# Macaron transformer block with routed feed-forwards and latent causal attention

A Trainium2 kernel in raw Bass, and a series of changes to it. Each change is traced through the code, then its result is given.

`program_order` builds one list of events, `sched`, and every engine walks it in order, handling only the kinds that belong to it. Each operand of `passes` is split into a high and a low F32R part, so that it forms a product from three matmuls per contraction block in one PSUM bank. A build-time loop hands the eight PSUM banks to events, through rings such as "H", through `queue` or by a fixed number, keeps the latest holder of each bank in `users`, and stores the holders that an event displaces in `before`. TensorE waits on `freed(*user)` for each of those before its first matmul. Many other orders are semaphore counts taken from `nth`, the position of an event among those of its kind.

## The inputs

The reference program's inputs, by name, type and shape:

~~~text
L0_attn_hidden_states: float32 [8, 1024, 512]
L0_attn_Wq: float32 [512, 512]
L0_attn_Wk_down: float32 [64, 512]
L0_attn_Wv_down: float32 [64, 512]
L0_attn_q_to_latent: float32 [16, 32, 64]
L0_attn_v_up: float32 [16, 64, 32]
L0_attn_Wout: float32 [512, 512]
L0_ffn_w_router: float32 [512]
L0_ffn_w_block: float32 [512, 512]
~~~

## The kernel

This version passes the check below. Parts that the changes do not touch are left out, as marked.

~~~python
from contextlib import ExitStack
import concourse.bass as bass
from concourse import mybir
F32 = mybir.dt.float32
F32R = mybir.dt.float32r
BF16 = mybir.dt.bfloat16
ACT = mybir.ActivationFunctionType
ALU = mybir.AluOpType
AX_X = mybir.AxisListType.X
P = 128
BANK = 512
EPS = 1e-5
CAPACITY = 0.75
FAR = -1e30
B, T, E, L, DH = 8, 1024, 512, 64, 32
HD = E
NT, NK, NQ, HQ, NC = T // P, E // P, HD // P, P // DH, T // BANK
TC = NT // NC
KEEP = max(1, int(T * CAPACITY))
SCALE = float(L) ** -0.5
SLOTS = 4
class Once:
    def __init__(self, eng):
        self.eng, self.seen = eng, {}
    def wait_ge(self, sem, value):
        if value > self.seen.get(sem.num, 0):
            self.seen[sem.num] = value
            self.eng.wait_ge(sem, value)
def width(c, j):
    return BANK - max(0, P * j - BANK * c)
def diagonal(c, j):
    return j >= TC * c
def key_width(i, n):
    return min(BANK, P * (i + 1) - BANK * n)
SCORES = [[(1, 0)], [(1, 1)], [(1, 2)], [(1, 3)], [(1, 4)], [(1, 5), (1, 7)], [(1, 6), (0, 2)], [(0, 0)], [(0, 1), (0, 3)]]
MAXIMA = [[(7, 0)], [(6, 0)], [(5, 0)], [(4, 0)], [(7, 1)], [(6, 1), (4, 1)], [(5, 1), (1, 0)], [(3, 0)], [(2, 0), (0, 0)]]
ADDED = [[(1, 0)], [(1, 1)], [(1, 2)], [(1, 3)], [(1, 4)], [(1, 5), (1, 7)], [(1, 6)], [(0, 0), (0, 2)], [(0, 1), (0, 3)]]
UNITS = len(SCORES)
LAST = {1: 6, 0: 8}
LAST_TILE = {1: 6, 0: 3}
UNIT_OF = {seg: u for u, segs in enumerate(SCORES) for seg in segs}
def score_parts(u):
    at, out = 0, []
    for c, j in SCORES[u]:
        out.append((c, j, at, width(c, j)))
        at += width(c, j)
    assert at == BANK
    return out
def max_parts(u):
    at, out = 0, []
    for i, n in MAXIMA[u]:
        out.append((i, n, at, key_width(i, n)))
        at += key_width(i, n)
    assert at == BANK
    return out
def weave(main, extra, first, last):
    out, at = [], 0
    for n, chunk in enumerate(main):
        out += chunk
        upto = len(extra) * min(max(n + 1 - first, 0), last - first) // (last - first)
        while at < upto:
            out += extra[at]
            at += 1
    while at < len(extra):
        out += extra[at]
        at += 1
    return out
def program_order():
    def stats(s, b, i):
        return [("ST", s, b, i)]
    def scales(s, b, c):
        return [("VA", s, b, c), ("RS", s, b, c), ("NM", s, b, c)]
    def dot(f, b, i):
        return [("SD", f, b, i)] + ([("SM", f, b, i // TC)] if i % TC == TC - 1 else [])
    def layer(f, b, i):
        return [("F", f, b, i), ("G", f, b, i)]
    def summed(b, i):
        return [("CB", 0, b, i)] + stats(1, b, i)
    def opening():
        out = []
        for c in range(NC):
            for i in range(TC * c, TC * (c + 1)):
                out += stats(0, 0, i)
            out += scales(0, 0, c)
        out += [("NO", 0, 0, 0), ("NO", 0, 0, 1)]
        for i in range(NT):
            out += [("T", 0, 0, i)] + ([("NO", 0, 0, i + 2)] if i + 2 < NT else []) + dot(0, 0, i)
            out += [("WS", 0)] if i == TC else [("SC", 0, 0, 0)] if i == 5 else []
        out += [("SC", 0, 0, 1)]
        for i in range(TC):
            out += layer(0, 0, i) + [("RT", 0, 0, 2 * i), ("RT", 0, 0, 2 * i + 1)]
            out += [("WS", 1), ("WS", 2), ("WS", 3)] if i == 1 else []
        out += [("RF", 0, 0)] + [("GX", 0, 0, i) for i in range(NT)]
        out += layer(0, 0, 4) + layer(0, 0, 5) + summed(0, 0) + summed(0, 1)
        out += layer(0, 0, 6) + summed(0, 2) + summed(0, 3) + scales(1, 0, 0) + [("WS", 4)] + layer(0, 0, 7)
        out += [("NO", 1, 0, 0), ("NO", 1, 0, 1)]
        after = [summed(0, 4), summed(0, 5), summed(0, 6), summed(0, 7) + scales(1, 0, 1)]
        for i in range(TC):
            out += [("T", 1, 0, i)] + ([("NO", 1, 0, i + 2)] if i + 2 < TC else []) + after[i]
        out += [("LAT", 0, 0), ("XS", 0, 0), ("NO", 1, 0, 4), ("NO", 1, 0, 5), ("K", 0, 0, 0)]
        out += [("Q", 0, 0, 0), ("T", 1, 0, 4), ("NO", 1, 0, 6), ("T", 1, 0, 5), ("NO", 1, 0, 7)]
        out += [("Q", 0, 1, 0), ("T", 1, 0, 6), ("T", 1, 0, 7)] + maxima(0, 0, 7) + [("LAT", 0, 1), ("XS", 0, 1)]
        out += [("XL", 1, 0), ("XL", 1, 1), ("K", 0, 0, 1), ("Q", 0, 0, 1)]
        beside = [[("Q", 0, 1, 1)], [("K", 0, 1, 0), ("K", 0, 1, 1)], [("V", 0, 0), ("V", 0, 1)], [("Q", 0, 2, 0)],
                  [("Q", 0, 2, 1)], [("Q", 0, 3, 0)], [("Q", 0, 3, 1)], [("V", 0, 2), ("V", 0, 3), ("V", 0, 4)]]
        for u, rest in zip((0, 1, 2, 3, 4, 5, 6, 8), beside):
            out += maxima(0, 0, u) + rest + sum([gathered(0, 0, c) for c in range(NC) if LAST[c] == u], [])
            out += turned(0, 0, 1) if u == 8 else []
        out += [("V", 0, 5), ("V", 0, 6), ("V", 0, 7), ("K", 0, 2, 0), ("K", 0, 2, 1)] + turned(0, 0, 0)
        return out + [("K", 0, 3, 0), ("K", 0, 3, 1)]
    def project(b, left):
        out = [("G", 0, b, 0), ("G", 0, b, 1)]
        out += layer(0, b, 2) + layer(0, b, 3) + summed(b, 0) + summed(b, 1)
        out += layer(0, b, 4) + summed(b, 2) + summed(b, 3) + scales(1, b, 0)
        out += layer(0, b, 5) + summed(b, 4) + [("NO", 1, b, 0)]
        out += layer(0, b, 6) + summed(b, 5) + [("NO", 1, b, 1)] + layer(0, b, 7)
        after = [summed(b, 6), [], [], summed(b, 7) + scales(1, b, 1)]
        for i in range(TC):
            out += [("T", 1, b, i)] + ([("NO", 1, b, i + 2)] if i + 2 < TC else []) + left[i] + after[i]
        out += [("LAT", b, 0), ("XS", b, 0), ("NO", 1, b, 4), ("NO", 1, b, 5)]
        out += [("Q", b, 0, 0), ("Q", b, 1, 0), ("K", b, 0, 0), ("T", 1, b, 4), ("NO", 1, b, 6)]
        out += [("Q", b, 2, 0), ("T", 1, b, 5), ("NO", 1, b, 7), ("T", 1, b, 6)] + maxima(b, 0, 7)
        out += [("Q", b, 3, 0), ("T", 1, b, 7)] + maxima(b, 0, 8) + [("LAT", b, 1), ("XS", b, 1)]
        out += [("XR", b - 1, 0), ("XR", b - 1, 1)]
        splits = [[("HS", b - 1, g, c)] for c in range(NC) for g in range(NQ)]
        keys = [[("K", b, n // NC, n % NC)] for n in range(NT)]
        loads = [[("W2", b - 1, "o", g)] for g in range(NQ)]
        out += [("Q", b, 0, 1)] + loads[0] + keys[1] + [("V", b, 0)] + splits[0] + [("V", b, 1)] + splits[1]
        out += [("Q", b, 1, 1)] + loads[1] + maxima(b, 0, 0) + splits[2] + [("Q", b, 2, 1)] + loads[2] + maxima(b, 0, 1) + splits[3]
        out += keys[2] + [("V", b, 2), ("Q", b, 3, 1)] + loads[3] + maxima(b, 0, 2) + keys[3] + [("V", b, 3)] + splits[4]
        out += keys[4] + [("V", b, 4)] + splits[5] + maxima(b, 0, 3) + keys[5] + [("V", b, 5)] + splits[6]
        out += keys[6] + [("V", b, 6)] + splits[7] + maxima(b, 0, 4) + keys[7] + [("V", b, 7)]
        return out
    def maxima(b, g, u):
        return [("MX", b, g, u, 0), ("MX", b, g, u, 1)]
    def gathered(b, g, c):
        return [("MC", b, g, c)]
    def turned(b, g, c):
        return [("XT", b, g, c)]
    def attention(b):
        units = [(g, u) for g in range(NQ) for u in range(UNITS)]
        groups = [[] for _ in range(NQ)]
        def combined(n, p):
            g, u = units[n]
            if g + 1 < NQ:
                return [("S", b, g, u, p), ("MX", b, g + 1, u, 1 - p)]
            return [("S", b, g, u, 0), ("S", b, g, u, 1)] if p == 0 else []
        def closes(n):
            g, u = units[n]
            return [(b, g + 1, c) for c in range(NC) if LAST[c] == u] if g + 1 < NQ else []
        def mask(n):
            g, u = units[n]
            return [("AM", b, g, c, j) for c, j in SCORES[u] if diagonal(c, j)]
        def added(n, add):
            g, u = units[n]
            return [(add, b, g, c, j) for c, j in ADDED[u]]
        def then(n, kind):
            g, u = units[n]
            return [(kind, b, g, c) for c in range(NC) if LAST[c] == u]
        def values(n):
            return added(n, "PV") + then(n, "AC")
        def sums(n):
            return added(n, "DEN") + then(n, "HT")
# ... lines 164 to 171 left out
    def back(b):
        def more(kind, *rest):
            return kind(b + 1, 0, *rest)
        def turn(i):
            return [("T", 2, b, i)] + ([("NO", 2, b, i + 2)] if i + 2 < NT else [])
        def added(i):
            return [("O", b, i)] + stats(2, b, i)
        out = added(0) + added(1) + more(maxima, 5) + added(2) + added(3) + scales(2, b, 0)
        out += added(4) + [("NO", 2, b, 0), ("NO", 2, b, 1)] + more(maxima, 6) + added(5) + turn(0)
        out += added(6) + more(gathered, 1) + turn(1) + added(7) + more(gathered, 0) + more(turned, 1)
        out += [("VA", 2, b, 1), ("RS", 2, b, 1)] + turn(2)[:1] + dot(1, b, 0) + [("NM", 2, b, 1)] + more(turned, 0)
        out += ([("W2", b + 2, "q", 0)] if b + 2 < B else [])
        out += layer(1, b, 0) + turn(3)[:1] + [("NO", 2, b, 4), ("NO", 2, b, 5)] + dot(1, b, 1) + dot(1, b, 2)
        out += layer(1, b, 1) + turn(4) + dot(1, b, 3) + turn(5) + dot(1, b, 4) + turn(6) + [("SC", 1, b, 0)] + turn(7) + dot(1, b, 5)
        out += layer(1, b, 2) + dot(1, b, 6) + dot(1, b, 7) + layer(1, b, 3) + [("SC", 1, b, 1)]
        out += layer(1, b, 4) + [("RT", 1, b, 0), ("RT", 1, b, 1)] + layer(1, b, 5)
        return out
    def closing(b, left):
        out = left[0] + [("HS", b, NQ - 1, 1)] + left[1] + left[2] + left[3] + [("HS", b, NQ - 1, 0)]
        def added(i):
            return [("O", b, i)] + stats(2, b, i)
        def turn(i):
            after = (i + 2) % NT
            return [("T", 2, b, i)] + ([("NO", 2, b, after)] if i % TC < 2 else [])
        for i in range(TC, NT):
            out += added(i)
        out += scales(2, b, 1) + [("NO", 2, b, 4), ("NO", 2, b, 5)] + added(0) + added(1) + turn(4)
        out += added(2) + turn(5) + dot(1, b, 4) + added(3) + turn(6) + dot(1, b, 5) + scales(2, b, 0) + turn(7) + dot(1, b, 6)
        out += dot(1, b, 7) + [("NO", 2, b, 0), ("NO", 2, b, 1)] + layer(1, b, 4) + [("SC", 1, b, 1)]
        out += dot(1, b, 0) + dot(1, b, 1) + dot(1, b, 2) + dot(1, b, 3) + turn(0)
        out += turn(1) + layer(1, b, 5) + [("SC", 1, b, 0)] + turn(2) + turn(3)
# ... lines 203 to 210 left out
    def ending(b):
        out = [[("RF", 1, b)] + [("GX", 1, b, i) for i in range(NT)]] + [[("CB", 1, b, i)] for i in range(NT)]
        out[TC] += [("OUT", b, 0)]
        out[-1] += [("OUT", b, 1)]
        return out
    sched = [("XL", 0, 0), ("XL", 0, 1)] + opening()
    for b in range(B):
        groups, left = attention(b)
        if b > 0:
# ... lines 220 to 223 left out
            tail = ending(b - 1)
            tail.append([("XL", b + 1, c) for c in range(NC)] if b + 1 < B else [("XR", b, c) for c in range(NC)])
            groups[0] = [weave(groups[0], tail, 3, len(groups[0]) // 2 + 3)]
        if b + 1 < B:
            ahead = [[e] for c in range(NC) for i in range(TC * c, TC * (c + 1))
                     for e in stats(0, b + 1, i) + (scales(0, b + 1, c) if i % TC == TC - 1 else [])]
            groups[1] = [weave(groups[1], ahead, 0, len(groups[1]))]
            groups[2] += [[("NO", 0, b + 1, 0), ("NO", 0, b + 1, 1)]]
            chunks = groups[3]
            for u in range(NT):
                chunks[2 * u] += [("T", 0, b + 1, u)]
                chunks[2 * u + 1] += [("NO", 0, b + 1, u + 2)] if u + 2 < NT else []
            for i in range(NT):
                chunks[i // 2] += dot(0, b + 1, i)
                chunks[6 + i] += [("RT", 0, b + 1, i)]
            chunks[3] += [("SC", 0, b + 1, 0)]
            chunks[5] += [("SC", 0, b + 1, 1)]
            chunks[14] += [("RF", 0, b + 1)] + [("GX", 0, b + 1, i) for i in range(NT)]
            chunks[15] += [("F", 0, b + 1, 0)]
            chunks[17] += [("F", 0, b + 1, 1)]
        else:
            for n, (g, c) in enumerate((g, 1 - c) for g in range(NQ - 1) for c in range(NC)):
                groups[NQ - 1][2 * n + 5] += [("HS", b, g, c)]
        sched += sum(sum(groups, []), [])
        if b + 1 < B:
            sched += project(b + 1, left) + back(b)
        else:
            sched += closing(b, left)
    beside, taken = {}, set()
    for e, after in zip(sched, sched[1:]):
        if e not in taken and e[0] in ("S", "MX") and after[0] in ("S", "MX") and (e[0] != after[0] or e[:4] == after[:4]):
            beside[e] = after
            taken.add(after)
    return sched, beside
def macaron(nc, x, w_q, w_lat, w_qk, w_vu, w_out, w_router, w_block, scratch_q, scratch_o, spill_x, out):
    sched, beside = program_order()
    assert len(set(sched)) == len(sched)
    nth, counts = {}, {}
    for e in sched:
        counts[e[0]] = nth[e] = counts.get(e[0], 0) + 1
    x1_nth, load_nth = {}, {}
    for e in sched:
        if e[0] in ("O", "CB"):
            x1_nth[e] = len(x1_nth) + 1
        if e[0] in ("XL", "XR"):
            load_nth[e] = 1 + sum(1 for o in load_nth if o[2] == e[2])
    steps = [e[1:4] for e in sched if e[0] == "S" and e[4] == 0]
    step_nth = {e: n for n, e in enumerate(steps)}
    beside_of = {m: e for e, m in beside.items()}
    ahead_of = {e: ("S", *e[1:4], 1) for e in beside if e[0] == "S" and e[4] == 0 and beside[e][0] == "MX"}
    begun = set(ahead_of.values())
    banks, users, ring = {}, {}, {}
    before = {}
    def take(kind, first, size, count):
        ring[kind] = ring.get(kind, 0) + count
        return [first + n % size for n in range(ring[kind] - count, ring[kind])]
    queue = list(range(6))
    def from_queue(count):
        own = queue[:count]
        del queue[:count]
        return own
    def used_by(one):
        for place, n in enumerate(banks[one]):
            users[n] = (one, place)
    def earlier_users(own):
        return [users[n] for n in own if n in users]
    for e in sched:
        k = e[0]
        if e in beside_of:
            continue
        if k == "S":
            one = beside[e]
            if e in begun:
                banks[one] = from_queue(2)
                before[one] = earlier_users(banks[one])
                used_by(one)
            else:
                own = from_queue(4)
                banks[e], banks[one] = own[0::2], own[1::2]
                before[e] = earlier_users(own)
                used_by(e)
                used_by(one)
            freeing = [banks[m][place] for place in range(2) for m in (e, one)]
            if e in ahead_of:
                second = ahead_of[e]
                banks[second] = from_queue(2)
                before[second] = earlier_users(banks[second])
                used_by(second)
            queue.extend(freeing)
            continue
        if k == "XT" and e[2] > 0 or k in ("T", "SC", "F") and e[1] == 0 and e[2] > 0 and (k != "F" or e[3] < 2):
            banks[e] = from_queue(1)
            before[e] = earlier_users(banks[e])
            used_by(e)
            queue.extend(banks[e])
            continue
        if k == "MX":
            early = e[2] == 0 and (e[3] not in (5, 6) or e[1] == 0)
            own = take("H", 0, 8, 4) if early else take("N", 0, 4, 4)
            banks[e], banks[beside[e]] = own[1::2], own[0::2]
        elif k == "XT":
            own = banks[e] = take("N", 0, 4, 1)
        elif k in ("PV", "DEN"):
            own = banks[e] = [6 + (k == "DEN")]
        elif (k in ("T", "SC", "F") and e[1] == 0) or (k == "T" and e[1] == 1 and e[3] < TC):
            own = banks[e] = take("G", 0, 6, 1)
        elif (k == "T" and e[1] == 1) or k in ("LAT", "Q", "K", "V"):
            own = banks[e] = take("H", 0, 8, 1)
        elif k == "F" and e[3] >= 6 and e[2] + 1 < B:
            own = banks[e] = [e[3]]
        elif k in ("T", "SC", "F", "O"):
            own = banks[e] = take("B", 4, 4, 1)
        else:
            continue
        if k in ("PV", "DEN") and e[4] > 0:
            continue
        before[e] = [users[n] for n in own if n in users]
        for one in (e, beside.get(e)):
            if one:
                for place, n in enumerate(banks[one]):
                    users[n] = (one, place)
    with ExitStack() as ctx:
        top = [-(-nc.sbuf_base // 32) * 32]
        def over(name, offset, shape, dt=F32):
            return nc.alloc_sbuf_tensor_at(name=name, shape=shape, dtype=dt, offset=offset)
        def sb(name, shape, dt=F32):
            size = 2 if dt == BF16 else 4
            for n in shape[1:]:
                size *= n
            offset = top[0]
            top[0] += -(-size // 32) * 32
            assert top[0] <= nc.sbuf_usable_end, (name, top[0], nc.sbuf_usable_end)
            return over(name, offset, shape, dt)
        def sem(name):
            return ctx.enter_context(nc.semaphore(name))
        x1 = sb("x1", [P, NT, E])
        wb_h, wb_l = sb("wb_h", [P, NK, E], F32R), sb("wb_l", [P, NK, E], F32R)
        w2_h, w2_l = sb("w2_h", [P, NK, E], F32R), sb("w2_l", [P, NK, E], F32R)
        wlat_h, wlat_l = sb("wlat_h", [P, NK, P], F32R), sb("wlat_l", [P, NK, P], F32R)
        wkv_h, wkv_l = sb("wkv_h", [P, HD], F32R), sb("wkv_l", [P, HD], F32R)
        wr = sb("wr", [P, E])
        region = [top[0] + 32768 * n for n in range(3)]
        top[0] += 3 * 32768
# ... lines 367 to 370 left out
        prs = [over(f"pr{n}", region[n], [P, SLOTS, HQ, BANK]) for n in range(3)]
        raw_b, raw_o, raw_q = (over(f"raw_{w}", region[0] + 8192 * n, [P, NK, E]) for n, w in enumerate("boq"))
        raw_lat = over("raw_lat", region[0] + 24576, [P, NK, P])
        raw_kv = over("raw_kv", region[0] + 26624, [P, HD])
# ... lines 375 to 381 left out
        srow, junk = sb("srow", [P, T]), sb("junk", [P, 2, T], BF16)
        lat_h, lat_l = over("lat_h", row_at, [P, T], F32R), over("lat_l", row_at + 4096, [P, T], F32R)
        rden = sb("rden", [P, BANK])
        rc = sb("rc", [P, BANK // DH, 1])
# ... lines 386 to 399 left out
        psum = ctx.enter_context(nc.psum_tensor("psum", [P, 8 * BANK], F32))
        def bank(e, place=0):
            return psum[:, BANK * banks[e][place]:BANK * (banks[e][place] + 1)]
# ... lines 403 to 415 left out
        q_done, qh_ready, ql_ready = sem("q_done"), sem("qh_ready"), sem("ql_ready")
        k_done, kh_ready, kl_ready = sem("k_done"), sem("kh_ready"), sem("kl_ready")
        v_done, v_ready = sem("v_done"), sem("v_ready")
        mx_done, mx_free, max_ready = sem("mx_done"), sem("mx_free"), sem("max_ready")
        s_done, exp_ready, mask_ready = sem("s_done"), sem("exp_ready"), sem("mask_ready")
        pv_done, ac_ready, den_done, den_free = sem("pv_done"), sem("ac_ready"), sem("den_done"), sem("den_free")
        xt_done, xt_free = sem("xt_done"), sem("xt_free")
        heads_ready, hsh_ready, hsl_ready, o_done = sem("heads_ready"), sem("hsh_ready"), sem("hsl_ready"), sem("o_done")
        def freed(e, place):
            k = e[0]
            if k == "S":
                return exp_ready, 2 * (nth[e] - 1) + place + 1
            if k == "MX":
                return mx_free, 2 * (nth[e] - 1) + place + 1
            if k == "PV":
                return ac_ready, nth["AC", *e[1:4]]
            if k == "DEN":
                return den_free, nth["HT", *e[1:4]]
            if k == "O":
                return x1_ready, x1_nth[e]
            if k == "F":
                return gelu_ready, nth["G", *e[1:]]
            sems = {"T": tl_ready, "SC": srow_ready, "LAT": latl_ready, "Q": ql_ready, "K": kl_ready,
                    "V": v_ready, "XT": xt_free}
            return sems[k], nth[e]
        def act_of(f, b, i):
            if f == 0:
                return nt_act[(b + 2) % 3][:, i, :, :]
            return act_b[:, i, :].rearrange("p (k t) -> p k t", k=NK)
        def nt_of(s, b):
            n = b % 3 if s == 2 else (b + 2) % 3
            return nt_h[n], nt_l[n]
        def heads_of(g, c):
            return ht[:, g, c * BANK:(c + 1) * BANK].rearrange("p (i t) -> p i t", t=P)
        def qk_of(b, g):
            return parts[(b + g // 2) % 3][4 * (g % 2):4 * (g % 2) + 4]
        def pr_of(b, g, u):
            return prs[(b + 2) % 3][:, (0, 2, 1, 3)[step_nth[b, g, u] % SLOTS], :, :]
        def exps_of(b, g, c, j):
            at, w = next((at, w) for *seg, at, w in score_parts(UNIT_OF[c, j]) if seg == [c, j])
            return pr_of(b, g, UNIT_OF[c, j])[:, :, at:at + w], w
# ... lines 457 to 461 left out
        def _(eng):
            sp = Once(eng)
            def rows(half):
                return slice(half * BANK, (half + 1) * BANK)
            raws = [(raw_b, w_block), (raw_lat, w_lat), (raw_kv, None), (raw_o, w_out), (raw_q, w_q)]
            for e in sched:
                k = e[0]
                if k == "XL":
                    b, c = e[1:]
                    if b == 1:
                        sp.wait_ge(x_sp[c], 16)
                        sp.wait_ge(no_ready, nth["NO", 1, 0, TC * c + TC - 1])
                    elif b > 1:
                        sp.wait_ge(x_out[c], 16 * (b - 1))
# ... lines 476 to 497 left out
                elif k == "XR":
                    b, c = e[1:]
                    if b + 1 < B:
                        sp.wait_ge(x_sp[c], 16 * (b + 2))
                        sp.wait_ge(no_ready, nth["NO", 1, b + 1, TC * c + TC - 1])
                    else:
                        sp.wait_ge(x_out[c], 16 * b)
# ... lines 505 to 539 left out
        def _(eng):
# ... lines 541 to 555 left out
            for e in sched:
# ... lines 557 to 563 left out
                elif k == "GX":
                    f, b, i = e[1:]
                    pool.wait_ge(route_ready, nth["RF", f, b])
                    pool.wait_ge(no_ready, nth["NO", 2 * f, b, i])
                    nc.gpsimd.tensor_scalar(x1[:, i, :], x1[:, i, :], gain[:, f, i:i + 1], shift[:, f, i:i + 1],
                                            ALU.mult, ALU.add).then_inc(gx_ready, 1)
# ... lines 570 to 583 left out
        def _(eng):
            act = Once(eng)
            def copy(dst, src):
                return nc.scalar.activation(dst, src, ACT.Copy)
# ... lines 588 to 590 left out
            for e in sched:
# ... lines 592 to 614 left out
                elif k == "SC":
                    f, b, c = e[1:]
                    latents = b + 1 if f and b + 1 < B else b if f else b - 1
                    if latents >= 0:
                        act.wait_ge(v_done, nth["V", latents, NT - 1])
                        act.wait_ge(k_done, nth["K", latents, NQ - 1, NC - 1])
                    if f or b:
                        act.wait_ge(route_ready, nth["RF", f, b] - 1)
# ... lines 623 to 631 left out
                elif k == "LAT":
                    b, c = e[1:]
                    act.wait_ge(lat_done, nth[e])
                    act.wait_ge(route_ready, nth["RF", 0, b])
                    copy(lat_h[:, c * BANK:(c + 1) * BANK], bank(e)).then_inc(lath_ready, 1)
                elif k == "Q":
                    b, g, c = e[1:]
# ... lines 639 to 642 left out
                elif k == "K":
                    b, g, c = e[1:]
                    act.wait_ge(k_done, nth[e])
                    copy(qk_of(b, g)[2][:, c * BANK:(c + 1) * BANK], bank(e)).then_inc(kh_ready, 1)
                elif k == "V":
                    act.wait_ge(v_done, nth[e])
                    copy(v_sb[:, e[2], :], bank(e)).then_inc(v_ready, 1)
                elif k == "HS":
# ... lines 651 to 658 left out
                elif k == "S":
# ... lines 660 to 662 left out
                    if n >= SLOTS:
                        was = steps[n - SLOTS]
                        act.wait_ge(den_done, max(nth["DEN", *was[0:2], *seg] for seg in SCORES[was[2]]))
                    if g == 0 and u in (0, 2) and b:
                        act.wait_ge(f_done, nth["F", 1, b - 1, TC - 1 if u == 0 else NT - 1])
                    for place in range(2):
# ... lines 669 to 677 left out
        def _(eng):
            pe = Once(eng)
            pe.wait_ge(consts, 7)
            pe.wait_ge(minus_ready, 1)
            def passes(o, a, b, n, a_cols, b_cols):
                terms = [(a[0], b[0]), (a[0], b[1]), (a[1], b[0])]
                for k in range(n):
                    for t, (lhs, rhs) in enumerate(terms):
                        m = eng.matmul(o, a_cols(lhs, k), b_cols(rhs, k), start=(k == 0 and t == 0),
                                       stop=(k == n - 1 and t == 2))
                return m
            def scores_pass(e, n, place, t):
# ... lines 690 to 695 left out
                if t < 3:
                    eng.matmul(o, (k_h, k_h, k_l)[t][own, P * j:P * (j + 1)], (q_h, q_l, q_h)[t][own, queries],
                               start=(t == 0 and at == 0), stop=False, skip_group_check=True)
                else:
                    m = eng.matmul(o, minus[row_at:row_at + 1, :].broadcast_to([1, P]), mrow[row_at:row_at + 1, queries],
                                   start=False, stop=True, skip_group_check=True)
                    if place == 1 and at + w == BANK:
                        m.then_inc(s_done, 1)
            def maxima_pass(e, n, place, t):
                b, g, u, p = e[1:]
                i, block, at, w = max_parts(u)[n]
                q_h, q_l, k_h, k_l = qk_of(b, g)
                own = slice(DH * (2 * p + place), DH * (2 * p + place + 1))
                m = eng.matmul(bank(e, place)[:, at:at + w], (q_h, q_h, q_l)[t][own, P * i:P * (i + 1)],
                               (k_h, k_l, k_h)[t][own, BANK * block:BANK * block + w], start=(t == 0 and at == 0),
                               stop=(t == 2), skip_group_check=True)
                if t == 2 and place == 1 and at + w == BANK:
                    m.then_inc(mx_done, 1)
            for e in sched:
                k = e[0]
                for user in before.get(e, ()):
                    pe.wait_ge(*freed(*user))
                if k == "T":
                    s, b, i = e[1:]
                    pe.wait_ge(no_ready, nth["NO", s, b, i])
                    slot = nth["NO", s, b, i] % 2
                    for n in range(NK):
                        m = eng.transpose(bank(e)[:, n * P:(n + 1) * P], norm[:, slot, n * P:(n + 1) * P], ident[:])
                    m.then_inc(t_done, 1)
                elif k == "SC":
                    f, b, c = e[1:]
                    pe.wait_ge(scol_ready, nth["SM", f, b, c])
                    for n in range(TC):
                        m = eng.transpose(bank(e)[:, n * P:(n + 1) * P], scol[:, TC * c + n:TC * c + n + 1].broadcast_to([P, P]),
                                          ident[:])
                    m.then_inc(sc_done, 1)
                elif k == "F":
                    f, b, i = e[1:]
                    pe.wait_ge(split, 2)
                    pe.wait_ge(tl_ready, nth["T", 2 * f, b, i])
                    passes(bank(e), nt_of(2 * f, b), (wb_h, wb_l), NK, lambda t, n: t[:, i, n, :],
                           lambda w, n: w[:, n, :]).then_inc(f_done, 1)
                elif k == "LAT":
                    b, c = e[1:]
                    pe.wait_ge(split, 4)
                    pe.wait_ge(tl_ready, nth["T", 1, b, TC * (c + 1) - 1])
                    passes(bank(e), (wlat_h, wlat_l), nt_of(1, b), NK, lambda w, n: w[:, n, :],
                           lambda t, n: t[:, TC * c:TC * (c + 1), n, :]).then_inc(lat_done, 1)
                elif k == "Q":
                    b, g, c = e[1:]
                    pe.wait_ge(split, 10)
                    if b >= 2:
                        pe.wait_ge(w2_in, w2_nth["W2", b, "q", 0])
                    pe.wait_ge(tl_ready, nth["T", 1, b, TC * (c + 1) - 1])
                    passes(bank(e), (w2_h, w2_l), nt_of(1, b), NK, lambda w, n: w[:, n, P * g:P * (g + 1)],
                           lambda t, n: t[:, TC * c:TC * (c + 1), n, :]).then_inc(q_done, 1)
                elif k == "K":
                    b, g, c = e[1:]
                    pe.wait_ge(split, 6)
                    pe.wait_ge(latl_ready, nth["LAT", b, c])
                    passes(bank(e), (wkv_h, wkv_l), (lat_h, lat_l), 1, lambda w, n: w[0:L, P * g:P * (g + 1)],
                           lambda t, n: t[0:L, c * BANK:(c + 1) * BANK]).then_inc(k_done, 1)
                elif k == "V":
                    b, i = e[1:]
                    pe.wait_ge(latl_ready, nth["LAT", b, i // TC])
                    passes(bank(e), (lat_h, lat_l), (wkv_h, wkv_l), 1, lambda t, n: t[L:P, P * i:P * (i + 1)],
                           lambda w, n: w[L:P, :]).then_inc(v_done, 1)
                elif k in ("S", "MX") and e not in beside_of:
                    pair = (e, beside[e])
                    for kind, b, g, u, p in pair:
                        if kind == "S":
                            for c, j in SCORES[u]:
                                pe.wait_ge(row[c], 16 * (NQ * b + g + 1))
                        else:
                            for i, n in MAXIMA[u]:
                                pe.wait_ge(kl_ready, nth["K", b, g, n])
                                pe.wait_ge(ql_ready, nth["Q", b, g, i // TC])
                    if e in begun:
                        for user in before[beside[e]]:
                            pe.wait_ge(*freed(*user))
                    for t in range(3 if e in begun else 4):
                        if t == 3 and e in ahead_of:
                            for user in before[ahead_of[e]]:
                                pe.wait_ge(*freed(*user))
                        for n in range(len(SCORES[e[3]])):
                            for m in pair:
                                for place in range(2):
                                    if m[0] == "S":
                                        scores_pass(m, n, place, t + (m in begun))
                                    elif t < 3:
                                        maxima_pass(m, n, place, t)
                                    elif e in ahead_of:
                                        scores_pass(ahead_of[e], n, place, 0)
                elif k == "XT":
                    b, g, c = e[1:]
                    pe.wait_ge(max_ready, nth["MC", b, g, c])
                    eng.transpose(bank(e)[0:HQ * TC, 0:P], mx[:, c, :, :].rearrange("p h i -> p (h i)"), ident[:]
                                  ).then_inc(xt_done, 1)
                elif k == "PV":
                    b, g, c, j = e[1:]
                    own, w = exps_of(b, g, c, j)
                    pe.wait_ge(exp_ready, 2 * nth["S", b, g, UNIT_OF[c, j], 1])
                    if diagonal(c, j):
                        pe.wait_ge(mask_ready, nth["AM", b, g, c, j])
                    pe.wait_ge(v_ready, nth["V", b, NT - 1])
                    for h in range(HQ):
                        m = eng.matmul(bank(e)[h * DH:(h + 1) * DH, BANK - w:BANK], v_sb[:, j, P * g + DH * h:P * g + DH * (h + 1)],
# ... lines 803 to 811 left out
                elif k == "O":
                    b, i = e[1:]
                    pe.wait_ge(w2_in, w2_nth["W2", min(b, B - 2), "o", NQ - 1])
                    pe.wait_ge(hsl_ready, nth["HS", b, NQ - 1, i // TC])
                    passes(bank(e), nt_of(2, b), (w2_h, w2_l), NK, lambda t, n: t[:, i, n, :],
                           lambda w, n: w[:, n, :]).then_inc(o_done, 1)
        @block.vector
        def _(eng):
            dve = Once(eng)
            count, junked = [0], [0, 0]
            def step(ins):
                count[0] += 1
                ins.then_inc(dve_step, 1)
                return count[0]
            def settled():
                dve.wait_ge(dve_step, count[0])
            lows = [(wb_l, raw_b, wb_h), (wlat_l, raw_lat, wlat_h), (wkv_l, raw_kv, wkv_h),
                    (w2_l, raw_o, w2_h), (w2_l, raw_q, w2_h)]
            dve.wait_ge(consts, 7)
            for e in sched:
                k = e[0]
                if k == "WS":
# ... lines 834 to 837 left out
                elif k == "ST":
                    s, b, i = e[1:]
                    if s == 0:
                        dve.wait_ge(x_in[i // TC], 16 * load_nth["XL", b, i // TC])
                    else:
                        dve.wait_ge(x1_ready, x1_nth[("CB", 0, b, i) if s == 1 else ("O", b, i)])
# ... lines 844 to 864 left out
                elif k == "SD":
# ... lines 866 to 869 left out
                    if latents >= 0:
                        dve.wait_ge(v_done, nth["V", latents, NT - 1])
                        dve.wait_ge(k_done, nth["K", latents, NQ - 1, NC - 1])
                    step(nc.vector.scalar_tensor_tensor(out=junk[:, 0, 0:E], in0=x1[:, i, :], scalar=mv[:, i, 0:1], in1=wr[:],
                                                        op0=ALU.subtract, op1=ALU.mult, accum_out=dots[:, i:i + 1]))
# ... lines 875 to 912 left out
                elif k == "LAT":
                    b, c = e[1:]
                    cols = slice(c * BANK, (c + 1) * BANK)
                    dve.wait_ge(lath_ready, nth[e])
                    nc.vector.tensor_tensor(lat_l[:, cols], bank(e), lat_h[:, cols].bitcast(F32), ALU.subtract).then_inc(latl_ready, 1)
                elif k == "Q":
                    b, g, c = e[1:]
# ... lines 920 to 977 left out
def kernel(**inputs):
# ... lines 979 to 996 left out
    aps = {name: nc.dram_tensor(f"{name}_dram", a.shape, F32, kind="ExternalInput").ap() for name, a in arrays.items()}
    shapes = {"scratch_q": (2, P, NK, E), "scratch_o": (2, P, NK, E), "spill_x": (2, T, E)}
    kept = [nc.dram_tensor(name, shape, F32, kind="Internal").ap() for name, shape in shapes.items()]
    result = nc.dram_tensor("out_dram", x.shape, F32, kind="ExternalOutput").ap()
# ... lines 1001 to 1004 left out
~~~

## The check

Each version is built for the chip and then run in the instruction-level simulator with its race detector on. The run must end, and the outputs must be finite and agree with the reference within bounds. A version can fail by a data race (a PSUM bank conflict among them), a semaphore race, a deadlock, NaN or inf, wrong values, a read of memory that it has not written, or a refusal by the build. The simulator fills memory that was never written with NaN and refuses most reads of bytes that still belong to an earlier tile.

## Change 1, to the kernel above

~~~diff
--- before.py
+++ after.py
@@ -125,7 +125,7 @@
         splits = [[("HS", b - 1, g, c)] for c in range(NC) for g in range(NQ)]
         keys = [[("K", b, n // NC, n % NC)] for n in range(NT)]
         loads = [[("W2", b - 1, "o", g)] for g in range(NQ)]
-        out += [("Q", b, 0, 1)] + loads[0] + keys[1] + [("V", b, 0)] + splits[0] + [("V", b, 1)] + splits[1]
+        out += [("Q", b, 0, 1)] + loads[0] + keys[1] + [("V", b, 1)] + splits[0] + splits[1]
         out += [("Q", b, 1, 1)] + loads[1] + maxima(b, 0, 0) + splits[2] + [("Q", b, 2, 1)] + loads[2] + maxima(b, 0, 1) + splits[3]
         out += keys[2] + [("V", b, 2), ("Q", b, 3, 1)] + loads[3] + maxima(b, 0, 2) + keys[3] + [("V", b, 3)] + splits[4]
         out += keys[4] + [("V", b, 4)] + splits[5] + maxima(b, 0, 3) + keys[5] + [("V", b, 5)] + splits[6]
~~~

The change removes `("V", b, 0)` from the schedule that `project` builds and places `("V", b, 1)` directly after `keys[1]`. Two things are to be checked: whether `v_sb[:, 0, :]` holds batch `b`'s values when PV reads tile `j = 0`, and whether the banks taken from the "H" ring and the counts in `nth` stay consistent with one V fewer per later batch.

`copy(v_sb[:, e[2], :], bank(e))` indexes `v_sb` by tile alone, so all batches share one slot per tile. `assert len(set(sched)) == len(sched)` allows each event once, so the removed `("V", b, 0)` was the only writer of tile 0 in batches 1 to 7. The remaining V events of such a batch fill tiles 1 to 7. `PV` reads `v_sb[:, j, ...]` for `j = 0` in `(1, 0)` and `(0, 0)` of `ADDED`. `width(1, 0)` and `width(0, 0)` are both 512, so all 1024 queries use tile 0. Its contents are still those of batch 0.

The bank loop and `nth` both run over the shortened `sched`. The "H" ring moves on seven times for V instead of eight, and `users` and `before` follow. `nth["V", b, NT - 1]` becomes 15 for batch 1, which is 8 plus 7, and seven copies bring `v_ready` to exactly that. The wait in `PV` passes, with nothing to reveal the missing tile. From batch 1 on, the weights of keys 0 to 127 multiply batch 0's values, and the output is wrong.

Verdict: it gives wrong values.

Result: the version gave wrong values.

~~~text
output 0 (8, 1024, 512): relative error 1.289e-01 (under 2e-2 is asked for); farthest at (3, 0, 163): 0.6645440459251404 for 7.425272464752197
~~~

## Change 2, to the kernel above

~~~diff
--- before.py
+++ after.py
@@ -97,17 +97,17 @@
         after = [summed(0, 4), summed(0, 5), summed(0, 6), summed(0, 7) + scales(1, 0, 1)]
         for i in range(TC):
             out += [("T", 1, 0, i)] + ([("NO", 1, 0, i + 2)] if i + 2 < TC else []) + after[i]
-        out += [("LAT", 0, 0), ("XS", 0, 0), ("NO", 1, 0, 4), ("NO", 1, 0, 5), ("K", 0, 0, 0)]
+        out += [("LAT", 0, 0), ("XS", 0, 0), ("NO", 1, 0, 4), ("NO", 1, 0, 5), ("K", 0, 0, 0), ("V", 0, 0)]
         out += [("Q", 0, 0, 0), ("T", 1, 0, 4), ("NO", 1, 0, 6), ("T", 1, 0, 5), ("NO", 1, 0, 7)]
         out += [("Q", 0, 1, 0), ("T", 1, 0, 6), ("T", 1, 0, 7)] + maxima(0, 0, 7) + [("LAT", 0, 1), ("XS", 0, 1)]
-        out += [("XL", 1, 0), ("XL", 1, 1), ("K", 0, 0, 1), ("Q", 0, 0, 1)]
-        beside = [[("Q", 0, 1, 1)], [("K", 0, 1, 0), ("K", 0, 1, 1)], [("V", 0, 0), ("V", 0, 1)], [("Q", 0, 2, 0)],
-                  [("Q", 0, 2, 1)], [("Q", 0, 3, 0)], [("Q", 0, 3, 1)], [("V", 0, 2), ("V", 0, 3), ("V", 0, 4)]]
+        out += [("XL", 1, 0), ("XL", 1, 1), ("K", 0, 0, 1), ("V", 0, 1), ("Q", 0, 0, 1)]
+        beside = [[("Q", 0, 1, 1)], [("K", 0, 1, 0), ("V", 0, 2)], [("K", 0, 1, 1), ("V", 0, 3)], [("Q", 0, 2, 0)],
+                  [("Q", 0, 2, 1)], [("Q", 0, 3, 0)], [("Q", 0, 3, 1)], [("K", 0, 2, 0), ("V", 0, 4), ("K", 0, 2, 1), ("V", 0, 5)]]
         for u, rest in zip((0, 1, 2, 3, 4, 5, 6, 8), beside):
             out += maxima(0, 0, u) + rest + sum([gathered(0, 0, c) for c in range(NC) if LAST[c] == u], [])
             out += turned(0, 0, 1) if u == 8 else []
-        out += [("V", 0, 5), ("V", 0, 6), ("V", 0, 7), ("K", 0, 2, 0), ("K", 0, 2, 1)] + turned(0, 0, 0)
-        return out + [("K", 0, 3, 0), ("K", 0, 3, 1)]
+        out += [("K", 0, 3, 0), ("V", 0, 6)] + turned(0, 0, 0)
+        return out + [("K", 0, 3, 1), ("V", 0, 7)]
     def project(b, left):
         out = [("G", 0, b, 0), ("G", 0, b, 1)]
         out += layer(0, b, 2) + layer(0, b, 3) + summed(b, 0) + summed(b, 1)
@@ -118,14 +118,14 @@
         for i in range(TC):
             out += [("T", 1, b, i)] + ([("NO", 1, b, i + 2)] if i + 2 < TC else []) + left[i] + after[i]
         out += [("LAT", b, 0), ("XS", b, 0), ("NO", 1, b, 4), ("NO", 1, b, 5)]
-        out += [("Q", b, 0, 0), ("Q", b, 1, 0), ("K", b, 0, 0), ("T", 1, b, 4), ("NO", 1, b, 6)]
+        out += [("Q", b, 0, 0), ("Q", b, 1, 0), ("K", b, 0, 0), ("V", b, 0), ("T", 1, b, 4), ("NO", 1, b, 6)]
         out += [("Q", b, 2, 0), ("T", 1, b, 5), ("NO", 1, b, 7), ("T", 1, b, 6)] + maxima(b, 0, 7)
         out += [("Q", b, 3, 0), ("T", 1, b, 7)] + maxima(b, 0, 8) + [("LAT", b, 1), ("XS", b, 1)]
         out += [("XR", b - 1, 0), ("XR", b - 1, 1)]
         splits = [[("HS", b - 1, g, c)] for c in range(NC) for g in range(NQ)]
         keys = [[("K", b, n // NC, n % NC)] for n in range(NT)]
         loads = [[("W2", b - 1, "o", g)] for g in range(NQ)]
-        out += [("Q", b, 0, 1)] + loads[0] + keys[1] + [("V", b, 0)] + splits[0] + [("V", b, 1)] + splits[1]
+        out += [("Q", b, 0, 1)] + loads[0] + keys[1] + [("V", b, 1)] + splits[0] + splits[1]
         out += [("Q", b, 1, 1)] + loads[1] + maxima(b, 0, 0) + splits[2] + [("Q", b, 2, 1)] + loads[2] + maxima(b, 0, 1) + splits[3]
         out += keys[2] + [("V", b, 2), ("Q", b, 3, 1)] + loads[3] + maxima(b, 0, 2) + keys[3] + [("V", b, 3)] + splits[4]
         out += keys[4] + [("V", b, 4)] + splits[5] + maxima(b, 0, 3) + keys[5] + [("V", b, 5)] + splits[6]
@@ -254,6 +254,10 @@
         if e not in taken and e[0] in ("S", "MX") and after[0] in ("S", "MX") and (e[0] != after[0] or e[:4] == after[:4]):
             beside[e] = after
             taken.add(after)
+    for e, after in zip(sched, sched[1:]):
+        if e[0] == "K":
+            assert after[0] == "V"
+            beside[e] = after
     return sched, beside
 def macaron(nc, x, w_q, w_lat, w_qk, w_vu, w_out, w_router, w_block, scratch_q, scratch_o, spill_x, out):
     sched, beside = program_order()
@@ -289,7 +293,7 @@
         return [users[n] for n in own if n in users]
     for e in sched:
         k = e[0]
-        if e in beside_of:
+        if e in beside_of and k != "V":
             continue
         if k == "S":
             one = beside[e]
@@ -339,7 +343,7 @@
             continue
         before[e] = [users[n] for n in own if n in users]
         for one in (e, beside.get(e)):
-            if one:
+            if one and (one == e or one[0] != "V"):
                 for place, n in enumerate(banks[one]):
                     users[n] = (one, place)
     with ExitStack() as ctx:
@@ -753,13 +757,19 @@
                     b, g, c = e[1:]
                     pe.wait_ge(split, 6)
                     pe.wait_ge(latl_ready, nth["LAT", b, c])
-                    passes(bank(e), (wkv_h, wkv_l), (lat_h, lat_l), 1, lambda w, n: w[0:L, P * g:P * (g + 1)],
-                           lambda t, n: t[0:L, c * BANK:(c + 1) * BANK]).then_inc(k_done, 1)
-                elif k == "V":
-                    b, i = e[1:]
+                    v = beside[e]
+                    i = v[2]
                     pe.wait_ge(latl_ready, nth["LAT", b, i // TC])
-                    passes(bank(e), (lat_h, lat_l), (wkv_h, wkv_l), 1, lambda t, n: t[L:P, P * i:P * (i + 1)],
-                           lambda w, n: w[L:P, :]).then_inc(v_done, 1)
+                    for user in before[v]:
+                        pe.wait_ge(*freed(*user))
+                    for t, (w, l) in enumerate([(wkv_h, lat_h), (wkv_h, lat_l), (wkv_l, lat_h)]):
+                        m = eng.matmul(bank(e), w[0:L, P * g:P * (g + 1)], l[0:L, c * BANK:(c + 1) * BANK],
+                                       start=(t == 0), stop=(t == 2))
+                        if t == 2:
+                            m.then_inc(k_done, 1)
+                        m = eng.matmul(bank(v), l[L:P, P * i:P * (i + 1)], w[L:P, :], start=(t == 0), stop=(t == 2))
+                        if t == 2:
+                            m.then_inc(v_done, 1)
                 elif k in ("S", "MX") and e not in beside_of:
                     pair = (e, beside[e])
                     for kind, b, g, u, p in pair:
~~~

The change schedules each V directly after a K, pairs them in `beside`, and issues their matmuls alternately in the K branch. Two things are to be checked: whether the paired K and V accumulate in different banks, each released by its `before` users before its first matmul, and whether every V's half of `lat_h` and `lat_l` is ready, under `latl_ready`, at its new place.

Each K and the V behind it take one bank each from `take("H", 0, 8, 1)`, hence neighbours: `("K", 0, 0, 0)` gets bank 1, `("V", 0, 0)` bank 2. `if e in beside_of and k != "V":` lets V reach its own turn, where `one == e` records it; `MX` unit 7, which takes banks 1 to 4 next, therefore awaits `v_ready`. K's displaced users are awaited at the loop head and V's by `for user in before[v]:`, ahead of all six matmuls. The Trainium skill's page "PSUM — Partial Sum Buffer" states that a group's first matmul clears flags only in its own bank, so the two alternating groups keep their sums.

V reads `l[L:P, P * i:P * (i + 1)]`, which lies in half `i // TC`, and the branch awaits `nth["LAT", b, i // TC]` besides K's half. VectorE raises `latl_ready` after `lath_ready`, so both parts are written. Tiles 0 to 3 of batch 0 need only `("LAT", 0, 0)`, and `("V", 0, 4)` follows `("LAT", 0, 1)`. In `project`, `("V", b, 0)` follows `("LAT", b, 0)` and all other tiles follow `("LAT", b, 1)`. Both waits name earlier events. `project` places all of `left` ahead of `("LAT", b, 0)`, so TensorE has issued every `PV` of batch `b - 1` before `("V", b, 0)`, and ScalarE's copy into `v_sb` awaits `v_done`, which follows them.

Verdict: it passes the check.

Result: the version passed the check.

## Change 3, on top of change 2

~~~diff
--- before.py
+++ after.py
@@ -757,19 +757,13 @@
                     b, g, c = e[1:]
                     pe.wait_ge(split, 6)
                     pe.wait_ge(latl_ready, nth["LAT", b, c])
-                    v = beside[e]
-                    i = v[2]
+                    passes(bank(e), (wkv_h, wkv_l), (lat_h, lat_l), 1, lambda w, n: w[0:L, P * g:P * (g + 1)],
+                           lambda t, n: t[0:L, c * BANK:(c + 1) * BANK]).then_inc(k_done, 1)
+                elif k == "V":
+                    b, i = e[1:]
                     pe.wait_ge(latl_ready, nth["LAT", b, i // TC])
-                    for user in before[v]:
-                        pe.wait_ge(*freed(*user))
-                    for t, (w, l) in enumerate([(wkv_h, lat_h), (wkv_h, lat_l), (wkv_l, lat_h)]):
-                        m = eng.matmul(bank(e), w[0:L, P * g:P * (g + 1)], l[0:L, c * BANK:(c + 1) * BANK],
-                                       start=(t == 0), stop=(t == 2))
-                        if t == 2:
-                            m.then_inc(k_done, 1)
-                        m = eng.matmul(bank(v), l[L:P, P * i:P * (i + 1)], w[L:P, :], start=(t == 0), stop=(t == 2))
-                        if t == 2:
-                            m.then_inc(v_done, 1)
+                    passes(bank(e), (lat_h, lat_l), (wkv_h, wkv_l), 1, lambda t, n: t[L:P, P * i:P * (i + 1)],
+                           lambda w, n: w[L:P, :]).then_inc(v_done, 1)
                 elif k in ("S", "MX") and e not in beside_of:
                     pair = (e, beside[e])
                     for kind, b, g, u, p in pair:
~~~

The change issues each K and each V again as a separate `passes` group in its own branch, keeping the paired order and the `beside` entries. Two things are to be checked: whether every V still reaches its branch once and waits there for its `before` users and `latl_ready`, and whether `k_done` and `v_done` still rise in the order that `nth` counts.

`assert len(set(sched)) == len(sched)` makes every V a single event, and the PE loop tests `elif k == "V":` without consulting `beside_of`; only the `S`/`MX` branch does that. The bank loop gives V its own turn through `k != "V"`, so `before[e]` exists for it. The loop head awaits that list: `("V", 0, 0)` takes bank 2, last held by `("T", 1, 0, 2)`, so the wait is `tl_ready` 11. The branch adds `latl_ready` at `nth["LAT", b, i // TC]`, the half that `P * i:P * (i + 1)` reads. The `wkv` parts are covered because the K just ahead has awaited `split` 6 on the same queue.

With `n` of 1, `passes` issues three matmuls and returns the last, which carries the increment. One K adds 1 to `k_done` and one V adds 1 to `v_done`, in the order of `sched`, the order that `nth` counts. ScalarE waits for exactly `nth[e]` in both of its branches. A batch has eight of each, ending in `("K", b, 3, 1)` and `("V", b, 7)`, the two counts that `SC` and `SD` await.

Verdict: it passes the check.

Result: the version passed the check.

## Change 4, on top of change 2

~~~diff
--- before.py
+++ after.py
@@ -343,7 +343,7 @@
             continue
         before[e] = [users[n] for n in own if n in users]
         for one in (e, beside.get(e)):
-            if one and (one == e or one[0] != "V"):
+            if one and one[0] != "V":
                 for place, n in enumerate(banks[one]):
                     users[n] = (one, place)
     with ExitStack() as ctx:
~~~

The change alters the condition on recording bank holders so that a V is no longer entered in `users`, even when the loop handles the V itself. Two things are to be checked: whether the next matmul into a V's bank starts only after the copy into `v_sb`, and whether `before[v]`, awaited ahead of the interleaved matmuls, names the last event that held that bank.

`("V", 0, 2)` takes bank 3, behind `("K", 0, 1, 0)` in bank 2. ScalarE reads bank 3 in the copy into `v_sb`, which raises `v_ready`. `MX` unit 2 then takes banks 4 to 7, the next K and V banks 0 and 1, and `MX` unit 3 banks 2 to 5. Unit 3's first matmul writes `own[1]`, bank 3. Its `before` list gives `kl_ready` 3 for bank 2, `mx_free` 15 for bank 4 and 13 for bank 5. For bank 3 `users` still names unit 0, p=1, place 1, the fourth `MX`, which is `mx_free` 8. `MAXIMA[3]` adds `("K", 0, 0, 0)` and `("Q", 0, 0, 1)`, both ahead of this V; `kl_ready` 3 concerns the K ahead of it. The list holds no `v_ready`.

When this V took bank 3, unit 0 really was its last holder, so `before[v]` protects V's own start. The missing entry hurts the event after it. TensorE can write bank 3 during ScalarE's read, and the Trainium skill's page "PSUM — Partial Sum Buffer" says that the hardware does not arbitrate such a pair.

Verdict: it fails with a data race.

Result: the version failed with a data race.

~~~text
PsumBankConflict: PSUM bank conflict (core 0): PE WRITE(psum) and the earlier Activation READ(psum) both use PSUM bank 3, partitions 0-31, and nothing orders them: the earlier instruction is Activation instruction #60 and engine PE is only synchronized with Activation instructions through #59. Two engines may not access one 2048-byte PSUM bank within the same 32-partition quadrant at the same time, reads included and whether or not their bytes overlap (here partitions 0-127 on Activation and 0-127 on PE): the bank is one single-ported RAM per partition and the hardware does not arbitrate. On trn2 the NEFF runs to completion and NRT reports TRAINIUM_NC_ERROR_TYPE_PSUM_COLLISION (NRT_EXEC_COMPLETED_WITH_ERR, code 1004), a colliding read can return corrupted data and a colliding Activation or DVE write is mostly dropped; measured for every pairing of a PE write, an Activation read or write and a DVE read or write in one block, clean across quadrants and across banks. Order the two with a semaphore wait, or put them on different banks. (neuron-cc's scheduler fences such pairs, in a pass concourse does not run; Tile serializes the accesses to each PSUM bank.)
[cut]
~~~
